# Filler matmuls on the tensor engine in the projection, kernel-3 maxima and final FFN phases of the sandwich kernel

A Trainium2 kernel in raw Bass, reviewed for correctness before it was run.

## The reference

~~~python
import numpy as np
import jax
import jax.numpy as jnp
def _softmax(x, axis=-1):
    return jax.nn.softmax(x, axis=axis)
def _gelu(x):
    return jax.nn.gelu(x, approximate=True)
def _silu(x):
    return jax.nn.silu(x)
def _sigmoid(x):
    return jax.nn.sigmoid(x)
def _layernorm(x, axis=-1, eps=1e-05):
    m = jnp.mean(x, axis=axis, keepdims=True)
    v = jnp.var(x, axis=axis, keepdims=True)
    return (x - m) / jnp.sqrt(v + eps)
def _scatter_add(tgt, idx, src, axis=0):
    return tgt.at[idx].add(src)
def _segment_sum(src, seg, n):
    return jax.ops.segment_sum(src, seg, n)
kernel_name = 'mk_sandwich_d1_jaxref_r4_7f2b18'
def setup_inputs(seed: int=0):
    np.random.seed(seed)
    _w = jnp.asarray
    def _L0_attn_setup():
        import jax, jax.numpy as jnp
        import numpy as np
        B, N, DIM = (4, 1024, 256)
        H, M = (16, 64)
        HD = DIM // H
        def iterative_inv(mat, n_iter=6):
            m = mat.shape[-1]
            I = jnp.eye(m, dtype=mat.dtype)
            K = mat
            denom = jnp.max(jnp.sum(K, axis=-2), axis=-1)[:, :, None, None]
            V = jnp.swapaxes(K, -1, -2) / denom
            for _ in range(n_iter):
                KV = jnp.matmul(K, V)
                V = jnp.matmul(0.25 * V, 13 * I - jnp.matmul(KV, 15 * I - jnp.matmul(KV, 7 * I - KV)))
            return V
        def _reference_tuple_inner(x, w_qkv, w_proj):
            b, n, c = x.shape
            qkv = (x @ w_qkv).reshape(b, n, 3, H, HD)
            qkv = jnp.transpose(qkv, (2, 0, 3, 1, 4))
            Q, K, V = (qkv[0], qkv[1], qkv[2])
            Q = Q / jnp.asarray(HD ** 0.5, dtype=Q.dtype)
            Q_l = Q.reshape(b, H, M, n // M, HD).mean(axis=-2)
            K_l = K.reshape(b, H, M, n // M, HD).mean(axis=-2)
            kernel1 = jax.nn.softmax(jnp.einsum('bhnd,bhmd->bhnm', Q, K_l), axis=-1)
            kernel2 = jax.nn.softmax(jnp.einsum('bhmd,bhkd->bhmk', Q_l, K_l), axis=-1)
            kernel3 = jax.nn.softmax(jnp.einsum('bhmd,bhnd->bhmn', Q_l, K), axis=-1)
            SV = jnp.matmul(jnp.matmul(kernel1, iterative_inv(kernel2)), jnp.matmul(kernel3, V))
            SV = jnp.transpose(SV, (0, 2, 1, 3)).reshape(b, n, c)
            out = SV @ w_proj
            return (out, SV)
        key = jax.random.key(seed)
        k1, k2, k3 = jax.random.split(key, 3)
        x = jax.random.normal(k1, (B, N, DIM), dtype=jnp.float32)
        w_qkv = jax.random.normal(k2, (DIM, 3 * DIM), dtype=jnp.float32) * 0.02
        w_proj = jax.random.normal(k3, (DIM, DIM), dtype=jnp.float32) * 0.02
        return {'x': x, 'w_qkv': w_qkv, 'w_proj': w_proj}
    _L0_attn_in = _L0_attn_setup()
    def _L0_ffn_setup():
        import jax, jax.numpy as jnp
        import numpy as np
        E = 8
        D = 256
        DO = 256
        R = 64
        H = 64
        B, T = (8, 512)
        key = jax.random.key(seed)
        ks = jax.random.split(key, 12)
        s = lambda k, shape, fan: jax.random.normal(k, shape, jnp.float32) / np.sqrt(fan)
        return {'x': jax.random.normal(ks[0], (B, T, D), jnp.float32), 'W_base': s(ks[1], (D, DO), D), 'b_base': jnp.zeros((DO,), jnp.float32), 'Wd1': s(ks[2], (E, D, H), D), 'bd1': jnp.zeros((E, H), jnp.float32), 'Wd2': s(ks[3], (E, H, D), H), 'bd2': jnp.zeros((E, D), jnp.float32), 'Wa_down': s(ks[4], (E, D, R), D), 'ba_down': jnp.zeros((E, R), jnp.float32), 'Wa_up': s(ks[5], (E, R, DO), R), 'ba_up': jnp.zeros((E, DO), jnp.float32)}
    _L0_ffn_in = _L0_ffn_setup()
    _d = {'L0_attn_x': _L0_attn_in['x'], 'L0_attn_w_qkv': _L0_attn_in['w_qkv'], 'L0_attn_w_proj': _L0_attn_in['w_proj'], 'L0_ffn_W_base': _L0_ffn_in['W_base'], 'L0_ffn_b_base': _L0_ffn_in['b_base'], 'L0_ffn_Wd1': _L0_ffn_in['Wd1'], 'L0_ffn_bd1': _L0_ffn_in['bd1'], 'L0_ffn_Wd2': _L0_ffn_in['Wd2'], 'L0_ffn_bd2': _L0_ffn_in['bd2'], 'L0_ffn_Wa_down': _L0_ffn_in['Wa_down'], 'L0_ffn_ba_down': _L0_ffn_in['ba_down'], 'L0_ffn_Wa_up': _L0_ffn_in['Wa_up'], 'L0_ffn_ba_up': _L0_ffn_in['ba_up']}
    _x0 = _d['L0_attn_x']
    _d['L0_attn_x'] = jax.random.normal(jax.random.fold_in(jax.random.key(seed), 1), (16, 1024, 256), dtype=_x0.dtype)
    del _x0
    return _d
def reference(L0_attn_x, L0_attn_w_qkv, L0_attn_w_proj, L0_ffn_W_base, L0_ffn_b_base, L0_ffn_Wd1, L0_ffn_bd1, L0_ffn_Wd2, L0_ffn_bd2, L0_ffn_Wa_down, L0_ffn_ba_down, L0_ffn_Wa_up, L0_ffn_ba_up):
    def _L0_attn_ref(x, w_qkv, w_proj):
        import jax, jax.numpy as jnp
        import numpy as np
        B, N, DIM = (4, 1024, 256)
        H, M = (16, 64)
        HD = DIM // H
        def iterative_inv(mat, n_iter=6):
            m = mat.shape[-1]
            I = jnp.eye(m, dtype=mat.dtype)
            K = mat
            denom = jnp.max(jnp.sum(K, axis=-2), axis=-1)[:, :, None, None]
            V = jnp.swapaxes(K, -1, -2) / denom
            for _ in range(n_iter):
                KV = jnp.matmul(K, V)
                V = jnp.matmul(0.25 * V, 13 * I - jnp.matmul(KV, 15 * I - jnp.matmul(KV, 7 * I - KV)))
            return V
        def _reference_tuple_inner(x, w_qkv, w_proj):
            b, n, c = x.shape
            qkv = (x @ w_qkv).reshape(b, n, 3, H, HD)
            qkv = jnp.transpose(qkv, (2, 0, 3, 1, 4))
            Q, K, V = (qkv[0], qkv[1], qkv[2])
            Q = Q / jnp.asarray(HD ** 0.5, dtype=Q.dtype)
            Q_l = Q.reshape(b, H, M, n // M, HD).mean(axis=-2)
            K_l = K.reshape(b, H, M, n // M, HD).mean(axis=-2)
            kernel1 = jax.nn.softmax(jnp.einsum('bhnd,bhmd->bhnm', Q, K_l), axis=-1)
            kernel2 = jax.nn.softmax(jnp.einsum('bhmd,bhkd->bhmk', Q_l, K_l), axis=-1)
            kernel3 = jax.nn.softmax(jnp.einsum('bhmd,bhnd->bhmn', Q_l, K), axis=-1)
            SV = jnp.matmul(jnp.matmul(kernel1, iterative_inv(kernel2)), jnp.matmul(kernel3, V))
            SV = jnp.transpose(SV, (0, 2, 1, 3)).reshape(b, n, c)
            out = SV @ w_proj
            return (out, SV)
        return _reference_tuple_inner(x, w_qkv, w_proj)[0]
    def _L0_ffn_ref(x, W_base, b_base, Wd1, bd1, Wd2, bd2, Wa_down, ba_down, Wa_up, ba_up):
        import jax, jax.numpy as jnp
        import numpy as np
        E = 8
        D = 256
        DO = 256
        R = 64
        H = 64
        B, T = (8, 512)
        base = jnp.einsum('btd,do->bto', x, W_base) + b_base
        h = jax.nn.relu(jnp.einsum('btd,edh->ebth', x, Wd1) + bd1[:, None, None, :])
        recon = jnp.einsum('ebth,ehd->ebtd', h, Wd2) + bd2[:, None, None, :]
        losses = jnp.mean((recon - x[None]) ** 2, axis=(2, 3))
        idx = jnp.argmin(losses, axis=0)
        a = jax.nn.relu(jnp.einsum('btd,bdr->btr', x, Wa_down[idx]) + ba_down[idx][:, None, :])
        adapter_out = jnp.einsum('btr,bro->bto', a, Wa_up[idx]) + ba_up[idx][:, None, :]
        return base + adapter_out
    x = L0_attn_x
    x = x + _layernorm(_L0_attn_ref(_layernorm(x, axis=-1), L0_attn_w_qkv, L0_attn_w_proj), axis=-1)
    x = x + _layernorm(_L0_ffn_ref(_layernorm(x, axis=-1), L0_ffn_W_base, L0_ffn_b_base, L0_ffn_Wd1, L0_ffn_bd1, L0_ffn_Wd2, L0_ffn_bd2, L0_ffn_Wa_down, L0_ffn_ba_down, L0_ffn_Wa_up, L0_ffn_ba_up), axis=-1)
    return x
_drawn_inputs = setup_inputs
def setup_inputs(seed=0):
    import zlib
    import numpy as np
    out = dict(_drawn_inputs(seed))
    spreads = {'L0_ffn_b_base': (0.0, 0.1),
     'L0_ffn_bd1': (0.0, 0.1),
     'L0_ffn_bd2': (0.0, 0.1),
     'L0_ffn_ba_down': (0.0, 0.1),
     'L0_ffn_ba_up': (0.0, 0.1)}
    factors = {}
    for name, (base, spread) in spreads.items():
        noise = np.random.default_rng([zlib.crc32(name.encode()), seed]).standard_normal(out[name].shape)
        drawn = base * np.exp(spread * noise) if base else spread * noise
        out[name] = jnp.asarray(drawn.astype(out[name].dtype))
    for name, factor in factors.items():
        out[name] = (out[name] * factor).astype(out[name].dtype)
    return out
~~~

## The kernel before

This version passed the check below.

Parts that the change does not touch are left out, as marked.

~~~python
from contextlib import ExitStack
import concourse.bass as bass
from concourse import mybir
F32 = mybir.dt.float32
F16 = mybir.dt.float16
U32 = mybir.dt.uint32
ALU = mybir.AluOpType
ACT = mybir.ActivationFunctionType
AX = mybir.AxisListType
class Signal:
    def __init__(self, sem, per_batch, unit=1):
        self.sem, self.per_batch, self.unit = sem, per_batch, unit
    def at(self, batch, events):
        return (batch * self.per_batch + events) * self.unit
def first(batch):
    return isinstance(batch, int) and batch == 0
def sandwich_kernel(nc, x, w_qkv, w_proj, W_base, b_base, Wd1, bd1, Wd2, bd2, Wa_down, ba_down, Wa_up, ba_up, out):
    B, N, C = x.shape
    P = 128
    T = N // P
    KC = C // P
    HEADS, M = 16, 64
    D = C // HEADS
    PAIRS = HEADS // 2
    GROUP = N // M
    NE, _, HID = Wd1.shape
    EP = NE // 2
    EH = NE * HID
    HALF = N // 2
    EPS = 1e-5
    TINY = 1e-15
    FOLD = 128.0
    XA = M + D
    HD2 = 2 * D
    GP = P // HD2
    GR = P + C + P
    ESLOTS = 8
    SHIFT = 1.0
    ctx = ExitStack()
    with ctx:
        def sb(name, shape, dt=F32):
            return ctx.enter_context(nc.sbuf_tensor(name, shape, dt))
        def sig(name, per_batch, unit=1):
            return Signal(ctx.enter_context(nc.semaphore(name)), per_batch, unit)
# ... lines 45 to 87 left out
        QS = sb("QS", [P, PAIRS, N], F16)
        KS = sb("KS", [P, PAIRS, N], F16)
# ... lines 90 to 93 left out
        LB = sb("LB", [P, 2, 2, 2, P], F16)
        LC = sb("LC", [P, 2, 2, M], F16)
        V = sb("V", [P, T, PAIRS, HD2])
        E = sb("E", [P, ESLOTS, HALF])
# ... lines 98 to 109 left out
        X = sb("X", [P, PAIRS, XA])
# ... lines 111 to 116 left out
        Z = sb("Z", [P, 3, PAIRS, D])
# ... lines 118 to 121 left out
        H = sb("H", [P, 2, T, EH], F16)
# ... lines 123 to 134 left out
        ringA = [ctx.enter_context(nc.psum_tensor(f"ringA{i}", [P, 512], F32)) for i in range(3)]
        ringF = [ctx.enter_context(nc.psum_tensor(f"ringF{i}", [P, 512], F32)) for i in range(2)]
        NS = [ctx.enter_context(nc.psum_tensor(f"NS{i}", [P, 512], F32)) for i in range(2)]
        KV = ctx.enter_context(nc.psum_tensor("KV", [P, 512], F32))
        USES_A = ([("pk", k) for k in range(4)] + [("kl", 0), ("ql", 0)] + [("pv", k) for k in range(2)]
# ... lines 140 to 148 left out
        AHEAD = ("pl",)
        USES_F = ([("xs", 0)] + [("h", k) for k in range(T)] + [("gr", k) for k in range(EP)] + [("ls", 0)]
# ... lines 151 to 188 left out
        s_apart = ctx.enter_context(nc.semaphore("apart"))
# ... lines 190 to 271 left out
        N_LOADS = 1 + KC * 2 + 1 + 1 + 6
        block = ctx.enter_context(nc.Block())
        POOL_FOLD = 3
        POOL_EARLY = 16
        POOL_ATTN = 21
        POOL_CONSTS = 34
        POOL_DONE = POOL_CONSTS + 14
        DVE_QKV_MAX = 2
        DVE_QKV_ROWS = 4
        DVE_QKV = 12
        DVE_FFN_SUMS = 14
        DVE_FFN_MAX = 15
        DVE_FFN_ROWS = 17
        DVE_FFN_SCALES = 22
# ... lines 286 to 289 left out
        def _(sp):
# ... lines 291 to 305 left out
            def first_transposes():
                for g in range(2):
                    sp.wait_ge(xlo.sem, xlo.at(0, g + 1))
                    sp.dma_start_transpose(xT[:, 4 * g:4 * g + 4, :, :, :].rearrange("p t a k n -> p (t a k) n"),
                                           xin16[:, 4 * g:4 * g + 4, :].rearrange("p t c -> p (t c)")).then_inc(xt_in.sem, 16)
            sp.wait_ge(s_setp.sem, POOL_ATTN)
            sp.dma_start(KlB[96:128, :, :], KlB[0:4 * PAIRS, :, :]).then_inc(s_const.sem, 16)
# ... lines 313 to 327 left out
            def transposes(b):
# ... lines 329 to 333 left out
                for g in range(2):
                    sp.wait_ge(xlo.sem, xlo.at(b, g + 1))
                    sp.sem_inc(s_apart, 1)
                    sp.dma_start_transpose(xT[:, 4 * g:4 * g + 4, :, :, :].rearrange("p t a k n -> p (t a k) n"),
                                           xin16[:, 4 * g:4 * g + 4, :].rearrange("p t c -> p (t c)")).then_inc(xt_in.sem, 16)
            def transposes2(b):
                if b > 0:
# ... lines 341 to 352 left out
            def body(b, more):
                if more:
                    sp.wait_ge(full["pl"].sem, full["pl"].at(b, 1))
                    sp.sem_inc(s_apart, 1)
                    sp.wait_ge(xt_in.sem, xt_in.at(b, 2))
                    sp.sem_inc(s_apart, 1)
                    sp.dma_start(xin[:, :, :], tok(x[b + 1, :, :])).then_inc(x_in.sem, 16)
                for j in range(4):
# ... lines 361 to 368 left out
                    S = KS if j < 2 else QS
# ... lines 370 to 392 left out
        def _(pool):
# ... lines 394 to 469 left out
            G = T // 2
# ... lines 471 to 494 left out
            def norm2(b):
# ... lines 496 to 501 left out
                for g in range(2):
                    pool.wait_ge(x2hi.sem, x2hi.at(b, g + 1))
                    pool.sem_inc(s_apart, 1)
                    pool.tensor_tensor(x16[:, g * G:(g + 1) * G, 1, :], yout[:, g * G:(g + 1) * G, :],
# ... lines 506 to 535 left out
        def _(act):
            A = nc.scalar.activation
# ... lines 538 to 581 left out
            def kernel2_transposed(b):
                for q in range(2):
                    act.wait_ge(k2t_full.sem, k2t_full.at(b, q + 1))
                    A(K2Tc[:, 4 * q:4 * q + 4, :], NS[1 - q][:, 0:4 * M].rearrange("p (a m) -> p a m", a=4), ACT.Copy)\
                        .then_inc(k2t_blk.sem, 1)
            def fold_rows3(b):
# ... lines 588 to 602 left out
            def ns_copy(b, k):
                for q in range(2):
                    act.wait_ge(ns_b.sem, ns_b.at(b, 2 * k + q + 1))
                    A(T1[:, 4 * q:4 * q + 4, :], NS[q][:, 0:4 * XA].rearrange("p (a n) -> p a n", a=4), ACT.Copy)\
                        .then_inc(ns_t.sem, 1)
            def attn_out(b, ks):
# ... lines 609 to 611 left out
            def halves2(b, groups):
                if not first(b):
                    act.wait_ge(full["gr"].sem, full["gr"].at(b - 1, EP))
                for g in groups:
                    act.wait_ge(xn2.sem, xn2.at(b, 4 * g + 4))
                    A(x16[:, 4 * g:4 * g + 4, 0, :], yout[:, 4 * g:4 * g + 4, :], ACT.Copy).then_inc(x2hi.sem, 1)
            def sums2(b):
                A(xsum[:, :], take(b, "xs", 0)[:, 0:KC], ACT.Copy).then_inc(freed["xs"].sem, 1)
# ... lines 620 to 649 left out
            def body(b, more):
                ffn = not first(b)
                staged(b, (0, 1))
                landmarks(b)
# ... lines 654 to 677 left out
                for k in range(5):
                    ns_copy(b, k)
                    if ffn and k == 4:
                        adapter(b - 1)
                    if first(b) and k == 0:
                        act.wait_ge(s_setpe.sem, 1)
                        for c in range(KC):
# ... lines 685 to 693 left out
                if ffn:
                    for k in range(4):
                        ffn_out(b - 1, k)
                if first(b):
                    ffn_reduction()
                for k in range(ESLOTS, 2 * ESLOTS):
# ... lines 700 to 719 left out
        def _(pe):
            MM = nc.tensor.matmul
            TR = nc.tensor.transpose
            made = [0]
            def ffn_weights(part):
                if part == 0:
# ... lines 726 to 730 left out
                    ins.then_inc(s_setpe.sem, 1)
                elif part == 1:
                    pe.wait_ge(s_w2t.sem, 2)
                    for k in range(KC):
# ... lines 735 to 745 left out
                    ins.then_inc(s_setpe.sem, 1)
                elif part == 2:
                    pe.wait_ge(s_set.sem, DVE_FFN_SUMS)
                    for q in range(EP):
                        for k in range(KC):
                            MM(ringF[0][:, q * P:(q + 1) * P], f_w2T[:, k, q, :], f_w2T[:, k, q, :], start=k == 0, stop=k == KC - 1)
                    for q in range(EP):
                        for k in range(KC):
                            MM(ringF[1][:, q * NE:(q + 1) * NE], f_w2T[:, k, q, :], b2T[:, k, :], start=k == 0, stop=k == KC - 1)
                    pe.wait_ge(s_set.sem, DVE_FFN_MAX)
                    TR(ringF[1][0:4, P:2 * P], amax[:, 0:4], identf[:, :])
                    for k in range(KC):
                        ins = MM(ringF[1][0:1, 64:64 + NE], onesf[:, 0:1], b2s[:, k, :], start=k == 0, stop=k == KC - 1)
                    ins.then_inc(s_setpe.sem, 1)
                elif part == 3:
                    pe.wait_ge(s_set.sem, DVE_FFN_ROWS)
                    MM(ringF[1][:, 80:84], mxb, identf[0:4, 0:4], start=True, stop=True).then_inc(s_setpe.sem, 1)
            pe.wait_ge(s_set.sem, DVE_QKV_MAX)
            TR(ringF[0][0:4, 0:P], amax[:, 0:4], identf[:, :]).then_inc(s_qkvpe.sem, 1)
            pe.wait_ge(s_set.sem, DVE_QKV_ROWS)
            MM(ringF[1][:, 80:84], mxb, identf[0:4, 0:4], start=True, stop=True).then_inc(s_qkvpe.sem, 1)
            PASSES = ((0, 0), (1, 0), (0, 1))
            def three(dst, left, right):
                n = 0
                for k in range(KC):
                    for a, c in PASSES:
                        ins = MM(dst, left(a, k), right(c, k), start=n == 0, stop=n == 3 * KC - 1)
                        n += 1
                return ins
            def done(ins, kind):
                ins.then_inc(full[kind].sem, 1)
            def get(b, kind, k):
                reader, batch, events = last_reader(b, kind, k)
                if not (isinstance(batch, int) and batch < 0):
                    pe.wait_ge(reader.sem, reader.at(batch, events))
                return bank(kind, k)
            def pool_tokens(b):
                pe.wait_ge(xhi.sem, xhi.at(b, 2))
                pe.wait_ge(xlo.sem, xlo.at(b, 2))
                ps = get(b, "pl", 0)
                for k in range(KC):
                    for t in range(T):
                        for h in range(2):
                            ins = MM(ps[:, k * M + 8 * t:k * M + 8 * t + 8],
                                     xin16[:, t, h * C + k * P:h * C + (k + 1) * P], pool16[:, :],
                                     start=h == 0, stop=h == 1)
                done(ins, "pl")
            def landmark_stacks(b):
                pe.wait_ge(freed["kl"].sem, freed["kl"].at(b, 1))
                for k in range(2):
                    ps = get(b, "lk", k)
                    for i in range(2):
                        q = 2 * k + i
                        for a, part in enumerate((0, 0, 1)):
                            ins = MM(ps[32 * a:32 * a + 32, i * 2 * P:(i + 1) * 2 * P], ident[:, 32 * q:32 * q + 32],
                                     LB[:, 0, part, :, :].rearrange("p g n -> p (g n)"), start=True, stop=True)
                    done(ins, "lk")
                ps = get(b, "lk", 2)
                for q in range(4):
                    for a, part in enumerate((0, 1, 0)):
                        ins = MM(ps[32 * a:32 * a + 32, q * P:(q + 1) * P], ident[:, 32 * q:32 * q + 32],
                                 LC[:, part, :, :].rearrange("p g m -> p (g m)"), start=True, stop=True)
                done(ins, "lk")
                pe.wait_ge(freed["ql"].sem, freed["ql"].at(b, 1))
                for k in range(2):
                    ps = get(b, "lq", k)
                    for i in range(2):
                        q = 2 * k + i
                        for a, part in enumerate((0, 0, 1)):
                            ins = MM(ps[32 * a:32 * a + 32, i * 2 * P:(i + 1) * 2 * P], ident[:, 32 * q:32 * q + 32],
                                     LB[:, 1, part, :, :].rearrange("p g n -> p (g n)"), start=True, stop=True)
                    done(ins, "lq")
            def tokens(b, ks):
                for k in ks:
                    j, h = k // 2, k % 2
                    c0 = (C if j < 2 else 0) + (j % 2) * P
                    ps = get(b, "pk", k)
                    if k == 0 and first(b):
                        pe.wait_ge(freed["pl"].sem, freed["pl"].at(0, 1))
                    done(three(ps[:, :], lambda a, kc: wqkv[:, a, kc, c0:c0 + P],
                               lambda a, kc: xT[:, 4 * h:4 * h + 4, a, kc, :]), "pk")
            def values(b, ks):
                for k in ks:
                    ps = get(b, "pv", k)
                    for i in range(2):
                        t = 2 * k + i
                        ins = three(ps[:, i * C:(i + 1) * C], lambda a, kc: xT[:, t, a, kc, :],
                                    lambda a, kc: wqkv[:, a, kc, 2 * C:3 * C])
                    done(ins, "pv")
            def project(b):
                pe.wait_ge(xt_in.sem, xt_in.at(b, 2))
                tokens(b, range(4))
                pe.wait_ge(freed["pl"].sem, freed["pl"].at(b, 1))
                for kind, c0 in (("kl", C), ("ql", 0)):
                    ps = get(b, kind, 0)
                    for g in range(2):
                        ins = three(ps[:, g * M:(g + 1) * M], lambda a, kc: wqkv[:, a, kc, c0 + g * P:c0 + (g + 1) * P],
                                    lambda a, kc: xlT[:, a, kc, :])
                    done(ins, kind)
                values(b, (0, 1))
                landmark_stacks(b)
            def kernel2_scores(b):
                pe.wait_ge(freed["lk"].sem, freed["lk"].at(b, 3))
                pe.wait_ge(freed["lq"].sem, freed["lq"].at(b, 2))
                if not first(b):
                    pe.wait_ge(th_done.sem, th_done.at(b - 1, 3))
                for p in range(PAIRS):
                    ins = MM(NS[0][:, p * M:(p + 1) * M], QlB[0:96, p, :], KlC[0:96, p, :], start=True, stop=True)
                ins.then_inc(s2_full.sem, 1)
            def halves(dst, left, right, p):
                for e in range(2):
                    r = slice(e * M, (e + 1) * M)
                    ins = MM(dst[r, :], left[r, p, :], right(r, e, p), start=True, stop=True)
                return ins
            def kernel2_transpose(b):
                pe.wait_ge(k2.sem, k2.at(b, 5))
                if not first(b):
                    pe.wait_ge(th_done.sem, th_done.at(b - 1, 4))
                for q in range(2):
                    for i in range(4):
                        ins = halves(NS[1 - q][:, i * M:(i + 1) * M], K2c,
                                     lambda r, e, p: identf[r, e * M:(e + 1) * M], 4 * q + i)
                    ins.then_inc(k2t_full.sem, 1)
            def denominator_rows(b):
                pe.wait_ge(dm.sem, dm.at(b, 1))
                TR(NS[1][0:PAIRS, 0:P], st2[:, 3, :], identf[:, :]).then_inc(ct_full.sem, 1)
            def first_iterate(b):
                pe.wait_ge(dm.sem, dm.at(b, 3))
                MM(NS[1][:, 256:256 + PAIRS], Wt[0:PAIRS, 0, :], identf[0:PAIRS, 0:PAIRS],
                   start=True, stop=True).then_inc(cb_full.sem, 1)
                pe.wait_ge(k2t_blk.sem, k2t_blk.at(b, 2))
                for p in range(PAIRS):
                    ins = halves(NS[0][:, p * M:(p + 1) * M], K2Tc, lambda r, e, p: K2Tc[r, p, :], p)
                ins.then_inc(a0_full.sem, 1)
            def maxima3(b, k):
# ... lines 881 to 896 left out
            def fold3_transpose(b):
                pe.wait_ge(m3_step.sem, m3_step.at(b, 4))
                done(TR(get(b, "f3", 0)[0:2 * PAIRS, :].bitcast(F16)[:, 0:P], F3[:, :, :].rearrange("p a j -> p (a j)"),
                        ident[:, :]), "f3")
            def fold1_transpose(b):
                pe.wait_ge(m1_step.sem, m1_step.at(b, 3))
                ps = get(b, "f1", 0)[0:4 * PAIRS, :].bitcast(F16)
                for t in range(T):
                    ins = TR(ps[:, t * P:(t + 1) * P], F1[:, t, :, :].rearrange("p a j -> p (a j)"), ident[:, :])
                done(ins, "f1")
            def scores3(b, k):
# ... lines 908 to 916 left out
            def sum_values(b, k):
                g, t = k // T, k % T
                pe.wait_ge(freed["s3"].sem, freed["s3"].at(b, k + 1))
                if k == 0:
                    pe.wait_ge(freed["pv"].sem, freed["pv"].at(b, 4))
                    if not first(b):
                        pe.wait_ge(w_done.sem, w_done.at(b - 1, 3))
                for i in range(2):
# ... lines 925 to 941 left out
            def ns_first(b, k):
# ... lines 943 to 946 left out
                for q in range(2):
                    if k:
                        pe.wait_ge(ns_x.sem, ns_x.at(b, 2 * k - 1 + q))
                    for p in range(4 * q, 4 * q + 4):
                        ins = halves(NS[q][:, (p % 4) * XA:(p % 4 + 1) * XA], X[:, :, 0:M], lambda r, e, p: X[r, p, :], p)
                    ins.then_inc(ns_full.sem, 1)
            def ns_second(b, k):
                for q in range(2):
                    pe.wait_ge(ns_t.sem, ns_t.at(b, 2 * k + q + 1))
                    for p in range(4 * q, 4 * q + 4):
                        ins = halves(NS[q][:, (p % 4) * XA:(p % 4 + 1) * XA], Bc, lambda r, e, p: T1[r, p, :], p)
                    ins.then_inc(ns_full.sem, 1)
            def thin(b, i, with_ffn):
# ... lines 960 to 964 left out
                for p in range(PAIRS):
                    ins = halves(NS[i % 2][:, p * D:(p + 1) * D], left,
                                 lambda r, e, p: X[r, p, M:XA] if i == 0 else Z[r, i - 1, p, :], p)
                ins.then_inc(th_full.sem, 1)
# ... lines 969 to 974 left out
            def sum_exponentials(b, i):
                pe.wait_ge(freed["s1"].sem, freed["s1"].at(b, GP * (i + 1)))
                if i == 2:
                    pe.wait_ge(freed["ss"].sem, freed["ss"].at(b, 1))
                if i == 3:
                    pe.wait_ge(freed["sv"].sem, freed["sv"].at(b, 2))
                done(tiled(bank("ss", i), lambda j: sel32[:, :], i), "ss")
            def attend(b, i):
                if i == 0:
# ... lines 984 to 986 left out
                if i == 3:
                    pe.wait_ge(freed["ss"].sem, freed["ss"].at(b, 3))
                done(tiled(bank("sv", i), lambda j: Yblk[:, (i % 2) * GP + j, :], i), "sv")
            def output_projection(b, ks):
# ... lines 991 to 1000 left out
            def channel_sums(b):
                pe.wait_ge(x2hi.sem, x2hi.at(b, 2))
                pe.wait_ge(x2lo.sem, x2lo.at(b, 2))
                ps = get(b, "xs", 0)
# ... lines 1005 to 1012 left out
            def hidden(b, t):
                if first(b) and t == 0:
                    pe.wait_ge(s_setp.sem, POOL_DONE)
                if t % 4 == 0:
# ... lines 1017 to 1024 left out
            def gram(b, q, tiles):
# ... lines 1026 to 1029 left out
                for t in tiles:
                    first, last = t == 0, t == T - 1
                    for i, (a, dst, src) in enumerate((
                            (0, ps[:, 0:P], H[:, 0, t, own]),
                            (0, ps[:, P:P + C], x16[:, t, 0, :]), (0, ps[:, P:P + C], x16[:, t, 1, :]),
                            (1, ps[:, P + C:GR], H[:, 0, t, own]), (1, ps[:, P:P + C], x16[:, t, 0, :]))):
                        ins = MM(dst, H[:, a, t, own], src, start=first and i == 0, stop=last and i >= 3, skip_group_check=True)
                if T - 1 in tiles:
                    done(ins, "gr")
# ... lines 1039 to 1045 left out
                done(ins, "ls")
            def adapter(b):
                pe.wait_ge(sel.sem, sel.at(b, 3))
                for k in range(2):
                    ps = get(b, "dn", k)
                    done(three(ps[0:HID, :], lambda a, kc: dsel[:, a, kc, :],
                               lambda a, kc: x2T[:, 4 * k:4 * k + 4, a, kc, :]), "dn")
            def ffn_bank(b, k):
                if k:
                    get(b, "ff", k)
                else:
                    pe.wait_ge(freed["dn"].sem, freed["dn"].at(b, 2))
            def ffn_part(b, k, i, part):
                t = 2 * k + i
                reg = bank("ff", k)[:, i * C:(i + 1) * C]
                for n in range(2 * part, 2 * part + 2):
                    kc, (a, c) = n // 3, PASSES[n % 3]
                    if n < 3 * KC:
                        MM(reg, x2T[:, t, a, kc, :], wbase[:, c, kc, :], start=n == 0, stop=False)
                    elif n == 3 * KC:
                        ins = MM(reg, hid[:, t * P:(t + 1) * P], usel[:, :], start=False, stop=True)
                        if i == 1:
                            done(ins, "ff")
            def ffn(b, k):
                ffn_bank(b, k)
                for i in range(2):
                    for part in range(4):
                        ffn_part(b, k, i, part)
            def body(b, more):
                ffn_too = not first(b)
                project(b)
                tokens(b, (4, 5))
                kernel2_scores(b)
                for k in range(4):
                    maxima3(b, k)
                tokens(b, (6,))
                for k in range(4, 16):
                    maxima3(b, k)
                    if k == 4:
                        tokens(b, (7,))
                    if k in (8, 12):
                        values(b, (k // 4,))
                if ffn_too:
                    channel_sums(b - 1)
                    hidden(b - 1, 0)
                fold3_transpose(b)
                if ffn_too:
                    for t in (1, 2, 3):
                        hidden(b - 1, t)
                for k in range(16):
                    maxima1(b, k)
                    scores3(b, k)
                    if k >= 2:
                        sum_values(b, k - 2)
                    if k == 6:
                        kernel2_transpose(b)
                    if ffn_too and k in (1, 3, 5, 7):
                        hidden(b - 1, 4 + k // 2)
                    if k == 10:
                        denominator_rows(b)
                    if k == 12:
                        first_iterate(b)
                for k in range(14, 16):
                    sum_values(b, k)
                if ffn_too:
                    gram(b - 1, 0, range(0, T // 2))
                values_transpose(b)
                fold1_transpose(b)
                if ffn_too:
                    gram(b - 1, 0, range(T // 2, T))
                for k in range(5):
                    ns_first(b, k)
                    if first(b):
                        ffn_weights(k)
                    if ffn_too and k < 3:
                        gram(b - 1, k + 1, range(0, T // 2))
                    elif ffn_too and k == 3:
                        losses(b - 1)
                    elif ffn_too:
                        adapter(b - 1)
                    if 1 <= k < 4:
# ... lines 1127 to 1133 left out
                    if ffn_too and k < 3:
                        gram(b - 1, k + 1, range(T // 2, T))
                    if ffn_too and k == 4:
                        ffn(b - 1, 0)
                for i in range(4):
                    thin(b, i, ffn_too and i > 0)
                    if i == 0:
                        sum_exponentials(b, 1)
                attend(b, 0)
                for k in range(8, 11):
                    scores1(b, k)
                attend(b, 1)
                for k in range(11, 14):
                    scores1(b, k)
                sum_exponentials(b, 2)
                for k in range(14, 16):
                    scores1(b, k)
                attend(b, 2)
                sum_exponentials(b, 3)
                output_projection(b, (0, 1))
                attend(b, 3)
                if more:
                    pool_tokens(b + 1)
                output_projection(b, (2, 3))
            pe.wait_ge(s_set.sem, 1)
            pool_tokens(0)
            pe.wait_ge(s_set.sem, DVE_QKV)
            pe.wait_ge(s_const.sem, 32)
            body(0, True)
            body(1, True)
            for b in range(2, B - 1):
                body(b, True)
            body(B - 1, False)
            channel_sums(B - 1)
            for t in range(T):
                hidden(B - 1, t)
            for q in range(EP):
                gram(B - 1, q, range(T))
            losses(B - 1)
            adapter(B - 1)
            for k in range(4):
                ffn(B - 1, k)
        @block.vector
        def _(dve):
            V_ = nc.vector
            made = [0]
            def step(ins):
                made[0] += 1
                ins.then_inc(s_set.sem, 1)
                dve.wait_ge(s_set.sem, made[0])
            def both(ins_list):
                step(ins_list[-1])
            def token_statistics(b, i, src, ready, per, tiles):
                for t in tiles:
                    if t % per == 0:
                        dve.wait_ge(ready.sem, ready.at(b, t // per + 1))
                    V_.bn_stats(stats[:, i, t, :], src[:, t, :]).then_inc(st_done[i].sem, 1)
            def aggregate(b, i):
                dve.wait_ge(st_done[i].sem, st_done[i].at(b, T))
                dve.sem_inc(s_apart, 1)
                for t in range(T):
                    V_.bn_aggr(mv[:, i, t, :], stats[:, i, t, :]).then_inc(st_done[i].sem, 1)
            amx = lambda dst, src, ax: V_.tensor_reduce(dst, src, ax, ALU.max, apply_absolute_value=True)
            def split(src, col, hi, lo):
                step(V_.tensor_scalar(src, src, inv_w[:, col:col + 1], None, ALU.mult))
                step(V_.tensor_copy(hi, src))
                step(V_.tensor_tensor(lo, src, hi, ALU.subtract))
            def maximum_rows(ps):
                step(V_.reduce_max(mxr, ps, AX.X))
                step(V_.tensor_copy(mxb, mxr.to_broadcast([4, P])))
            def scales(cols):
                step(V_.tensor_scalar(scale_w[:, cols], ringF[1][:, 80 + cols.start:80 + cols.stop], TINY, None, ALU.max))
                step(V_.tensor_scalar(scale_w[:, cols].bitcast(U32), scale_w[:, cols].bitcast(U32), 0x7F800000, None, ALU.bitwise_and))
                step(V_.reciprocal(inv_w[:, cols], scale_w[:, cols]))
            dve.wait_ge(s_setp.sem, POOL_EARLY)
            V_.reduce_sum(head_mask[:, :], hm4.rearrange("p q j -> p j q"), AX.X)
            step(V_.tensor_copy(ident[:, :], identf[:, :]))
            token_statistics(0, 0, xin, x_in, T, range(T))
            aggregate(0, 0)
# ... lines 1213 to 1222 left out
            step(V_.tensor_scalar(score_scale[:, :], score_scale[:, :], D ** -0.5, None, ALU.mult))
            split(f_qkv, 0, wqkv[:, 0, :, :], wqkv[:, 1, :, :])
            assert made[0] == DVE_QKV, made[0]
            dve.wait_ge(s_load.sem, 16 * N_LOADS)
# ... lines 1227 to 1275 left out
            def staged(b, ks):
                for k in ks:
                    j, h = k // 2, k % 2
                    dve.wait_ge(pk_hi.sem, pk_hi.at(b, k + 1))
                    cols = slice(h * HALF, (h + 1) * HALF)
                    V_.tensor_tensor(stage[:, j % 2, 1, cols], bank("pk", k)[:, :], stage[:, j % 2, 0, cols],
                                     ALU.subtract).then_inc(freed["pk"].sem, 1)
            def landmarks(b):
                for n, kind in enumerate(("kl", "ql")):
# ... lines 1285 to 1288 left out
                    for h in range(2):
                        cols = slice(h * M, (h + 1) * M)
                        ins = V_.scalar_tensor_tensor(out=LB[:, n, 1, :, cols], in0=ps, scalar=head_mask[:, h:h + 1],
                                                      in1=LB[:, n, 0, :, cols], op0=ALU.mult, op1=ALU.subtract)
                    ins.then_inc(freed[kind].sem, 1)
            bcast = lambda v, n: v.unsqueeze(2).to_broadcast([v.shape[0], PAIRS, n])
            def kernel2_softmax(b):
                dve.wait_ge(s2_full.sem, s2_full.at(b, 1))
                s2 = NS[0][:, :].rearrange("p (a m) -> p a m", a=PAIRS)
                V_.reduce_max(st2[:, 0, :], s2, AX.X).then_inc(k2.sem, 1)
                dve.wait_ge(k2.sem, k2.at(b, 1))
# ... lines 1300 to 1310 left out
            def denominator_maxima(b):
                dve.wait_ge(ct_full.sem, ct_full.at(b, 1))
                V_.reduce_max(dmax[:, :], NS[1][0:PAIRS, 0:P].rearrange("p (a m) -> p a m", a=2), AX.X).then_inc(dm.sem, 1)
                dve.wait_ge(dm.sem, dm.at(b, 2))
                V_.tensor_copy(dmaxb, dmax[:, :].unsqueeze(2).to_broadcast([PAIRS, 2, M])).then_inc(dm.sem, 1)
            def first_iterate(b):
                dve.wait_ge(cb_full.sem, cb_full.at(b, 1))
                V_.reciprocal(cinv[:, :], NS[1][:, 256:256 + PAIRS]).then_inc(dm.sem, 1)
                dve.wait_ge(dm.sem, dm.at(b, 4))
                dve.wait_ge(a0_full.sem, a0_full.at(b, 1))
                V_.tensor_tensor(X[:, :, 0:M], NS[0][:, :].rearrange("p (a m) -> p a m", a=PAIRS), bcast(cinv[:, :], M),
                                 ALU.mult).then_inc(a0_done.sem, 1)
            def maxima3(b, k):
# ... lines 1324 to 1337 left out
            def fold1_rows(b):
# ... lines 1339 to 1343 left out
                F = flat(F1[:, :, :, :])
# ... lines 1345 to 1369 left out
            def ns_b_blocks(b, k):
                dve.wait_ge(ns_g.sem, ns_g.at(b, k + 1))
                for q in range(2):
                    dve.wait_ge(ns_full.sem, ns_full.at(b, 4 * k + q + 1))
                    ps = NS[q][:, 0:4 * XA].rearrange("p (a n) -> p a n", a=4)
                    V_.scalar_tensor_tensor(out=Bc[:, 4 * q:4 * q + 4, :], in0=ps[:, :, 0:M], scalar=-0.25,
                                            in1=G7[:, 4 * q:4 * q + 4, :], op0=ALU.mult, op1=ALU.add).then_inc(ns_b.sem, 1)
            def ns_update(b, k):
                for q in range(2):
                    dve.wait_ge(ns_full.sem, ns_full.at(b, 4 * k + q + 3))
                    ps = NS[q][:, 0:4 * XA].rearrange("p (a n) -> p a n", a=4)
                    V_.scalar_tensor_tensor(out=X[:, 4 * q:4 * q + 4, :], in0=X[:, 4 * q:4 * q + 4, :], scalar=3.25,
                                            in1=ps, op0=ALU.mult, op1=ALU.add).then_inc(ns_x.sem, 1)
            def thin(b, i):
                dve.wait_ge(th_full.sem, th_full.at(b, i + 1))
                ps = NS[i % 2][:, 0:PAIRS * D].rearrange("p (a d) -> p a d", a=PAIRS)
                if i < 2:
                    V_.scalar_tensor_tensor(out=Z[:, i, :, :], in0=X[:, :, M:XA], scalar=(7.0, 15.0)[i], in1=ps,
                                            op0=ALU.mult, op1=ALU.subtract).then_inc(th_done.sem, 1)
                elif i == 2:
                    dve.wait_ge(u_done.sem, u_done.at(b, 1))
                    V_.scalar_tensor_tensor(out=Z[:, 2, :, :], in0=ps, scalar=-0.25, in1=u325[:, :, :],
# ... lines 1392 to 1396 left out
            def invert_sums(b, i, part):
                cols = slice((i // 2) * HALF + part * HALF // 2, (i // 2) * HALF + (part + 1) * HALF // 2)
                if part == 0:
                    dve.wait_ge(full["ss"].sem, full["ss"].at(b, i + 1))
                ins = V_.reciprocal(svT[:, i % 2, cols], bank("ss", i)[:, part * HALF // 2:(part + 1) * HALF // 2])
                if part:
                    ins.then_inc(freed["ss"].sem, 1)
            def attended(b, i):
                half = svT[:, i % 2, (i // 2) * HALF:(i // 2 + 1) * HALF]
                dve.wait_ge(freed["ss"].sem, freed["ss"].at(b, i + 1))
                V_.tensor_tensor(half, half, take(b, "sv", i)[:, :], ALU.mult).then_inc(freed["sv"].sem, 1)
            def hidden(b, t):
# ... lines 1409 to 1420 left out
            def gram(b, q):
                if q == 0:
                    if not first(b):
                        dve.wait_ge(freed["gr"].sem, freed["gr"].at(b - 1, EP))
                else:
# ... lines 1426 to 1556 left out
_INS = ['L0_attn_x', 'L0_attn_w_qkv', 'L0_attn_w_proj', 'L0_ffn_W_base', 'L0_ffn_b_base', 'L0_ffn_Wd1', 'L0_ffn_bd1',
        'L0_ffn_Wd2', 'L0_ffn_bd2', 'L0_ffn_Wa_down', 'L0_ffn_ba_down', 'L0_ffn_Wa_up', 'L0_ffn_ba_up']
_OUTS = [((16, 1024, 256), 'float32')]
def kernel(**inputs):
# ... lines 1561 to 1566 left out
    for name in _INS:
        a = _np.ascontiguousarray(inputs[name])
        arrays[f"in_{name}_dram"] = a
        args.append(nc.dram_tensor(f"in_{name}_dram", a.shape, _mybir.dt.from_np(a.dtype), kind="ExternalInput").ap())
    for i, (shape, dtype) in enumerate(_OUTS):
        dt = _mybir.dt.from_np(_np.dtype(dtype))
        args.append(nc.dram_tensor(f"out_{i}_dram", shape, dt, kind="ExternalOutput").ap())
# ... lines 1574 to 1578 left out
~~~

## The change

The change keeps the PE array's clock from dropping to its cold rate while the tensor engine waits on other engines. A helper, `keep_warm`, issues matmuls of `ident` against `wqkv` into `NS[1]`, a PSUM bank that is idle in those phases and whose contents nobody reads. The helper runs before the first projection, between the `maxima3` steps, around the first batch's `fold3_transpose`, and around the last `channel_sums`. New waits on `freed["ss"]`, `xt_in` and `x2hi` place the filler after the last reader of the bank and close to the real work.

~~~diff
--- before.py
+++ after.py
@@ -778,8 +778,11 @@
                 reader, batch, events = last_reader(b, kind, k)
                 if not (isinstance(batch, int) and batch < 0):
                     pe.wait_ge(reader.sem, reader.at(batch, events))
                 return bank(kind, k)
+            def keep_warm(cols, times=1):
+                for _ in range(times):
+                    MM(NS[1][:, 0:cols], ident[:, :], wqkv[:, 0, 0, 0:cols], start=True, stop=True)
             def pool_tokens(b):
                 pe.wait_ge(xhi.sem, xhi.at(b, 2))
                 pe.wait_ge(xlo.sem, xlo.at(b, 2))
                 ps = get(b, "pl", 0)
@@ -832,8 +835,11 @@
                         ins = three(ps[:, i * C:(i + 1) * C], lambda a, kc: xT[:, t, a, kc, :],
                                     lambda a, kc: wqkv[:, a, kc, 2 * C:3 * C])
                     done(ins, "pv")
             def project(b):
+                if first(b):
+                    pe.wait_ge(xt_in.sem, xt_in.at(0, 1))
+                    keep_warm(512, 8)
                 pe.wait_ge(xt_in.sem, xt_in.at(b, 2))
                 tokens(b, range(4))
                 pe.wait_ge(freed["pl"].sem, freed["pl"].at(b, 1))
                 for kind, c0 in (("kl", C), ("ql", 0)):
@@ -1075,21 +1081,33 @@
                 ffn_too = not first(b)
                 project(b)
                 tokens(b, (4, 5))
                 kernel2_scores(b)
+                if not first(b):
+                    pe.wait_ge(freed["ss"].sem, freed["ss"].at(b - 1, 4))
                 for k in range(4):
+                    if k:
+                        keep_warm(512)
                     maxima3(b, k)
                 tokens(b, (6,))
                 for k in range(4, 16):
+                    if k == 5:
+                        keep_warm(512, 8)
+                    elif k not in (4, 9, 13):
+                        keep_warm(512)
                     maxima3(b, k)
                     if k == 4:
                         tokens(b, (7,))
                     if k in (8, 12):
                         values(b, (k // 4,))
                 if ffn_too:
                     channel_sums(b - 1)
                     hidden(b - 1, 0)
+                if first(b):
+                    keep_warm(512, 6)
                 fold3_transpose(b)
+                if first(b):
+                    keep_warm(512, 6)
                 if ffn_too:
                     for t in (1, 2, 3):
                         hidden(b - 1, t)
                 for k in range(16):
@@ -1163,9 +1181,13 @@
             body(1, True)
             for b in range(2, B - 1):
                 body(b, True)
             body(B - 1, False)
+            pe.wait_ge(freed["ss"].sem, freed["ss"].at(B - 1, 4))
+            pe.wait_ge(x2hi.sem, x2hi.at(B - 1, 1))
+            keep_warm(512, 12)
             channel_sums(B - 1)
+            keep_warm(512, 12)
             for t in range(T):
                 hidden(B - 1, t)
             for q in range(EP):
                 gram(B - 1, q, range(T))
~~~

## The check

The check is the build for the chip, then a run in the instruction-level simulator with its race detector on. The run must end, and the outputs must be finite and agree with the reference within bounds. The ways it can end:

A. it passes
B. a data race: two accesses to the same memory (SBUF, PSUM or DRAM) that nothing orders, a PSUM bank conflict among them
C. a semaphore race: a wait that different increments can meet, or an increment or clear that is not ordered with a wait and can change what the wait sees
D. deadlock or hang: instructions wait on each other for ever, whether the build finds the cycle, the simulator stops, or the run times out
E. NaN or inf turns up in an output or on the way
F. wrong values: finite, but they differ from the reference by more than the check allows
G. a read of memory that was never written or still holds another tile's data, or an access out of bounds
H. the build refuses the kernel: no space, an operand or instruction that the hardware rules do not allow, or a check of the builder such as low-precision accumulation
I. the chip stops the program with an error

## The review, before the run

**Filler operands.** `ident` and `wqkv[:, 0, 0, 0:512]` are fp16. They are written by DVE setup steps that end at `DVE_QKV`. PE passes `pe.wait_ge(s_set.sem, DVE_QKV)` before `body(0)`, and nothing visible writes either one later. The slice fits, because `values` reads columns up to `3 * C` = 768. The output is [128, 512] fp32, exactly one bank. Shapes and initialisation look safe.

**Bank `NS[1]` against other engines.** Within a batch it is written by `kernel2_transpose`, `denominator_rows`, `first_iterate`, the Newton-Schulz steps and `thin` 1 and 3. The waits suggest that it also holds `sv` 1 and then `ss` 3, since `sum_exponentials` waits `freed["sv"].at(b, 2)` for i = 3.

- For b > 0 the filler follows `freed["ss"].at(b - 1, 4)`. DVE increments that on the second half of `invert_sums`, after both reads.
- `output_projection(b - 1, (2, 3))` needs the second token half of `svT`. PE should therefore already be ordered behind every `ss` and `sv` read of that batch, whichever bank each one uses.
- The next real writer is `kernel2_transpose`, at k == 6 of the `scores3` loop. All body filler precedes it in PE order. ACT reads the bank only after `k2t_full`.
- `kernel2_softmax` reads `NS[0]`, a different bank.
- In batch 0 the visible setup matmuls use only `ringF`. In the tail, the visible FFN work is on ring banks.

No data race or bank conflict found.

**Accumulation bits.** Each filler matmul is `start=True, stop=True`. `start` clears bits over that bank only, and no group is open in `NS[1]` at those places. The real writers start their own groups. PE matmuls land in program order. The products are finite and unread.

**Deadlock.** `freed["ss"].at(b - 1, 4)` should be reached before PE leaves body(b - 1). `x2hi.at(B - 1, 1)` is weaker than the `x2hi.at(b, 2)` that `channel_sums` already waits for. `xt_in.at(0, 1)` is weaker than the existing `xt_in.at(b, 2)`. The filler increments nothing, so no count shifts. It adds 3 + 8 + 8 = 19 matmuls per body, plus 8 + 6 + 6 = 20 in the first batch and 12 + 12 = 24 in the tail.

**Semaphore `xt_in`: the least trusted place.** The new line is `pe.wait_ge(xt_in.sem, xt_in.at(0, 1))`. The transposes end in `.then_inc(xt_in.sem, 16)`, so this is a wait for 16 if the signal's unit is 16.

`first_transposes` issues two DMAs on that semaphore. Before g = 1 it waits only for `xlo.at(0, 2)`, never for the g = 0 DMA. Both can be in flight, each adding 16.

The Trainium skill's DMA page says two DMAs on one queue are not ordered in completion. It also says that a partial count on a shared semaphore may be filled by increments of both. So 16 may come from g = 0, from g = 1, or from eight engines of each.

The other visible waits on DMA semaphores ask for the full outstanding total:
- `xt_in.at(b, 2)` on PE and SP;
- `s_const.sem, 32`;
- `16 * N_LOADS`;
- one DMA per batch on `x_in`.

This wait breaks that pattern. The filler reads nothing from `xT`, and the real reads still follow the wait for 2, so values stay right. A detector that checks which increments can meet a wait has cause to report it all the same.

Two things could clear it. The detector may treat DMAs of one queue as completing in order. The hidden wait in `hidden` under `if t % 4 == 0:` may also be a partial wait of the same kind that already passes; those lines are not shown.

**Numerics.** Nothing that reaches the output changes.

Chances: A 0.36, B 0.04, C 0.53, D 0.02, E 0.005, F 0.01, G 0.01, H 0.02, I 0.005.

Forecast: C

## The result

The version failed with a semaphore race.

~~~text
SemaphoreRace: PE (I-6822) waits for semaphore $171 x_transposed >= 16, which can be met by SP (I-72) (incremented it to 16) and also by SP (I-74) (incremented it to 32): on hardware the wait may pass after either.
~~~

## The repair

A later version passed the same check. Against the failing version:

~~~diff
--- before.py
+++ after.py
@@ -831,20 +831,19 @@
                 for k in ks:
                     ps = get(b, "pv", k)
                     for i in range(2):
                         t = 2 * k + i
                         ins = three(ps[:, i * C:(i + 1) * C], lambda a, kc: xT[:, t, a, kc, :],
                                     lambda a, kc: wqkv[:, a, kc, 2 * C:3 * C])
                     done(ins, "pv")
             def project(b):
                 if first(b):
-                    pe.wait_ge(xt_in.sem, xt_in.at(0, 1))
-                    keep_warm(512, 8)
+                    keep_warm(512, 10)
                 pe.wait_ge(xt_in.sem, xt_in.at(b, 2))
                 tokens(b, range(4))
                 pe.wait_ge(freed["pl"].sem, freed["pl"].at(b, 1))
                 for kind, c0 in (("kl", C), ("ql", 0)):
                     ps = get(b, kind, 0)
                     for g in range(2):
                         ins = three(ps[:, g * M:(g + 1) * M], lambda a, kc: wqkv[:, a, kc, c0 + g * P:c0 + (g + 1) * P],
                                     lambda a, kc: xlT[:, a, kc, :])
                     done(ins, kind)
~~~

## Why

**The lines.** The change adds this to `project(b)`, under `if first(b):`

`pe.wait_ge(xt_in.sem, xt_in.at(0, 1))`

`Signal.at` returns `(batch * self.per_batch + events) * self.unit`. The tool reports a threshold of 16, so one event is worth 16 units and the wait asks for one transpose. The guard lets it run only in `body(0)`, so it is one instruction. It is the only printed wait for 16 on this signal; the older waits use `xt_in.at(b, 2)`, which is 32 for batch 0.

**Who increments.** In `first_transposes`, SP runs a loop of two trips. Each trip waits for `xlo.at(0, g + 1)` and then issues `sp.dma_start_transpose(...)` with `.then_inc(xt_in.sem, 16)`. Before the second transpose SP waits only for the second `xlo` event, never for the first transpose to finish. Both DMAs can therefore be in flight on one semaphore.

**How the message comes about.**
- In the simulated run, SP (I-72) took the semaphore to 16 and SP (I-74) took it to 32. Those values fit the two trips of `first_transposes`, starting from 0.
- Nothing orders the two completions, so the second DMA can supply the 16 that PE waits for.
- The detector reports exactly that: the wait "can be met by SP (I-72) ... and also by SP (I-74)". The value 16 does not say which half of `xT` has landed.

The wait for 32 is not open to this. Batch 0 has only these two increments before it, so 32 means both have completed, in either order.

**The repair.** The deciding line is the removal of `pe.wait_ge(xt_in.sem, xt_in.at(0, 1))`. With it goes the only printed partial wait on this DMA semaphore.

This is a cure and does not merely silence the check. The wait protected no data: the filler multiplies `ident` by `wqkv`, and `tokens`, which reads `xT`, still follows `pe.wait_ge(xt_in.sem, xt_in.at(b, 2))`. The filler operands are still covered by `pe.wait_ge(s_set.sem, DVE_QKV)`, which PE passes before `body(0, True)`. What is lost is placement: the filler now starts when PE reaches it, without waiting for a transpose.

Raising `keep_warm(512, 8)` to `keep_warm(512, 10)` has nothing to do with the race. It only lengthens the burst.

**What was not at fault.** The repair leaves the rest of the change alone, and the later version passed. This includes the `freed["ss"]` waits and all other filler in `NS[1]`. It also includes `x2hi.at(B - 1, 1)`, a partial wait too. That one is on a signal which ACT increments from its own instructions in `halves2`, and ScalarE runs its queue in order, so the increments come in the order in which ACT issues them. The calls of `halves2` are left out, but Pool's `norm2` waits for `x2hi.at(b, g + 1)` before it handles group g, which fits group 0 coming first.

**Other repairs, not run.** Giving each transpose its own semaphore would keep a wait for the first half and make it exact. Making SP wait for the first transpose before issuing the second would also order the increments, at the cost of serialising them.

**Not settled.** The line that gives the signal the name `x_transposed` is left out; the name, the threshold and the SP increments all fit `xt_in`. Whether 10 filler matmuls keep the array warm as well as the removed placement would have is not shown.

## On a chip

On a chip the wait could pass after either transpose, or on a mix of partial increments from both. This follows from the Trainium skill's page "DMA: Bandwidth & Descriptors", which says that DMAs on one queue are not ordered in completion and that two in flight on one semaphore can fill each other's count. By the code the output would not change, because the filler does not read `xT` and the real reads wait for both transposes; only the start of the filler would move.

## The review in hindsight

The review forecast the right letter and named the line. The deciding step was to look at the producers and not only at the count: "Before g = 1 it waits only for `xlo.at(0, 2)`, never for the g = 0 DMA." From this it concluded that 16 may come from either transpose, which is what the tool reports.

It also separated the two questions correctly: values stay right because the wait for 2 follows, and the detector still has cause to object.

One step was thin. The review cleared `xt_in.at(0, 1)` and `x2hi.at(B - 1, 1)` for deadlock as "weaker" than waits already present. It then gave no reason why the second partial wait is safe from a semaphore race while the first is not. The reason is in the printed code: `x2hi` is incremented by ACT instructions in `halves2`, which complete in order, while `xt_in` is incremented by two DMAs that need not.

## What to carry to other kernels

When a change adds a wait for fewer events than a DMA semaphore has outstanding, list the DMAs that increment it and check whether something makes each one complete before the next is started. Where several can be in flight together, a threshold that only some of them must reach has no definite meaning, and waiting for it is a semaphore race even when the waiting code reads none of the data. For increments attached to the compute instructions of one in-order engine, as ScalarE's in `halves2`, check instead the order in which that engine issues them and that nothing else increments the signal. For a wait used only for timing, dropping it may cost nothing in correctness; otherwise wait for the full outstanding total, make each DMA complete before the next is started, or give each DMA in flight its own semaphore.
